# A change to a kernel

A Trainium2 kernel in raw Bass. Each change is traced through the code before it is run; then its result is given, and at the end why.

## The inputs

From the reference program:

~~~python
kernel_name = 'mk_gnn_resnorm_d4_gnn_r32_eda0b3'
~~~

The reference program's inputs, by name, type and shape:

~~~text
x: float32 [3125, 64]
src: int32 [100000]
dst: int32 [100000]
edge_attr_16: float32 [100000, 16]
edge_attr_64: float32 [100000, 64]
edge_attr_9: float32 [100000, 9]
edge_type_64: int32 [100000]
edge_weight1: float32 [100000, 1]
L0_gnn_W_l: float32 [64, 64]
L0_gnn_b_l: float32 [64]
L0_gnn_W_r: float32 [64, 64]
L0_gnn_b_r: float32 [64]
L0_gnn_W_e: float32 [16, 64]
L0_gnn_att: float32 [4, 16]
L0_gnn_bias: float32 [64]
L0_gnn_gamma: float32 [64]
L0_gnn_beta: float32 [64]
L1_gnn_Wq: float32 [64, 128]
L1_gnn_Cqk: float32 [64, 9, 128]
L1_gnn_Cv: float32 [64, 9, 128]
L1_gnn_k_w1: float32 [64, 64]
L1_gnn_k_b1: float32 [64]
L1_gnn_k_w2: float32 [64, 128]
L1_gnn_k_b2: float32 [128]
L1_gnn_v_w1: float32 [64, 64]
L1_gnn_v_b1: float32 [64]
L1_gnn_v_w2: float32 [64, 128]
L1_gnn_v_b2: float32 [128]
L1_gnn_W_out: float32 [128, 64]
L1_gnn_W_self: float32 [64, 64]
L1_gnn_gamma: float32 [64]
L1_gnn_beta: float32 [64]
L2_gnn_Wq: float32 [64, 64]
L2_gnn_bq: float32 [64]
L2_gnn_Wk: float32 [64, 64]
L2_gnn_bk: float32 [64]
L2_gnn_Wv: float32 [64, 64]
L2_gnn_bv: float32 [64]
L2_gnn_Wo: float32 [64, 64]
L2_gnn_bo: float32 [64]
L2_gnn_Wf: float32 [64, 64]
L2_gnn_bf: float32 [64]
L2_gnn_gamma: float32 [64]
L2_gnn_beta: float32 [64]
L3_gnn_basis: float32 [64, 64, 64]
L3_gnn_comp: float32 [64, 64]
L3_gnn_bias: float32 [64]
L3_gnn_res_w: float32 [64, 64]
L3_gnn_res_b: float32 [64]
L3_gnn_gamma: float32 [64]
L3_gnn_beta: float32 [64]
~~~

## The kernel

This version passes the check below. Parts that the changes do not touch are left out, as marked.

~~~python
import concourse.bass as bass
from concourse import mybir
from contextlib import ExitStack
F32 = mybir.dt.float32
I32 = mybir.dt.int32
BF16 = mybir.dt.bfloat16
F32R = mybir.dt.float32r
ALU = mybir.AluOpType
ACT = mybir.ActivationFunctionType
AX = mybir.AxisListType
NODES, EDGES, D = 3125, 100000, 64
P = 128
K = 25
NP = NODES // K
NPAD = P * K
C = 8
J = 784
NCH = J // C
EPAD = P * J
RELS = 64
SH = 9
CH = 16
HEADS = [4, 8, 4, 4]
SUMS = [68, 136, 68, 64]
ROW = [s + h for s, h in zip(SUMS, HEADS)]
NEG = -1.0e30
GROUPS = [(k, min(4, K - k)) for k in range(0, K, 4)]
# ... lines 28 to 37 left out
V_AT = {n: i * 64 for i, n in enumerate(V_NAMES)}
V_ALL = 64 * len(V_NAMES)
def graph_kernel(nc, x, dst_shifted, src, ea16, ea64t, ea9t, etype, ew, w64, we, cfix, w2, b1, b2, wout, vecs, basis,
# ... lines 41 to 48 left out
    rel_tab = dram("rel_tab", [NPAD * RELS, 64])
    scan_tabs = [dram(f"scan{l}", [EPAD, ROW[l]]) for l in range(4)]
    carry_tabs = [dram(f"carry{l}", [NPAD, ROW[l]]) for l in range(4)]
    relidx = dram("relidx", [P, J], I32)
    spread = dram("spread", [EPAD, 64])
# ... lines 54 to 56 left out
    def unique(name):
        uses[name] = uses.get(name, 0) + 1
        return name if uses[name] == 1 else f"{name}_{uses[name]}"
    top = ExitStack()
    with top:
        def sb(name, shape, dt=F32, ctx=top):
            return ctx.enter_context(nc.sbuf_tensor(unique(name), shape, dt))
        X = sb("X", [P, K, D])
# ... lines 65 to 67 left out
        WO_T = sb("WO_T", [P, 64])
        RESW_T = sb("RESW_T", [64, 64])
        COMP_T = sb("COMP_T", [64, 64])
# ... lines 71 to 82 left out
        parked = top.enter_context(nc.semaphore("parked"))
# ... lines 84 to 88 left out
        def phase_semaphore(name):
            sem = nc.alloc_semaphore(unique(name))
# ... lines 91 to 96 left out
        def over_nodes(v, n=NP):
            return v[0:n, :].unsqueeze(1).to_broadcast([n, K, v.shape[1]])
# ... lines 99 to 121 left out
        def wait(eng, sem, value):
            if not isinstance(value, int) or value > 0:
                eng.wait_ge(sem, value)
                if eng is nc.sync and not isinstance(value, int):
                    eng.sem_inc(parked, 1)
        SEGS = 2 * P
        SEG = EPAD // SEGS
        KT = K + 1
        NULL = sb("NULL", [P, sum(ROW)], F32)
        blanks = ExitStack()
        ZERO = sb("ZERO", [P, 14 * 64], F32, blanks)
        BLANKS = J // 56
        spread_zeroed = top.enter_context(nc.semaphore("spread_zeroed"))
        carries_nulled = top.enter_context(nc.semaphore("carries_nulled"))
        segments = dst_shifted[0:EPAD].rearrange("(q s) -> q s", s=SEG)
        with ExitStack() as ctx:
            def s(name):
                return phase_semaphore(name)
            DSTX = sb("DSTX", [P, 2, J], I32, ctx)
            NEXT = sb("NEXT", [P, 2], I32, ctx)
            TYPES = sb("TYPES", [P, 2, J], I32, ctx)
            RIDX = sb("RIDX", [P, J], I32, ctx)
# ... lines 144 to 150 stand in the diff
            FB = ctx.enter_context(nc.psum_tensor(unique("FB"), [P, 512], F32))
            PR = [ctx.enter_context(nc.psum_tensor(unique(f"PR{b}"), [P, 512], F32)) for b in range(2)]
# ... lines 153 to 159 stand in the diff
            with nc.Block() as block:
                @block.sync
                def _(sp):
                    sp.dma_start(DSTX[:, 0, :], dst_shifted[1:1 + EPAD].rearrange("(p j) -> p j", j=J))\
# ... lines 164 to 171 left out
                    sp.dma_start(X[:, :, :], x.rearrange("(p k) f -> p k f", k=K)).then_inc(loaded, 16)
                    sp.dma_start(VEC[:, :], vecs.to_broadcast([P, V_ALL])).then_inc(loaded, 16)
                    sp.dma_start(WO_T[:, :], wout).then_inc(loaded, 16)
                    sp.wait_ge(zeroed, 1)
                    def blank_spread(pieces):
                        for a in pieces:
                            sp.dma_start(spread.rearrange("(p a m) f -> p a (m f)", a=BLANKS, m=56)[:, a, :]
                                         .rearrange("p (r f) -> p r f", r=4),
# ... lines 180 to 196 stand in the diff
                def _(pool):
                    nc.gpsimd.memset(ONES[:, :], 1.0).then_inc(consts, 1)
                    nc.gpsimd.memset(IDENT[:, :], 0.0).then_inc(consts, 1)
                    nc.gpsimd.iota(TH[:, :], [[1, KT]], base=0, channel_multiplier=K).then_inc(consts, 1)
                    pool.wait_ge(consts, 3)
                    nc.gpsimd.affine_select(out=IDENT[:, :], in_=IDENT[:, :], compare_op=ALU.not_equal, fill=1.0,
                                            base=0, pattern=[[-1, P]], channel_multiplier=1).then_inc(consts, 1)
                    nc.gpsimd.memset(ZERO[:, :], 0.0).then_inc(zeroed, 1)
                    for l in range(4):
                        at = sum(ROW[:l])
# ... lines 207 to 213 stand in the diff
                                in_offset=bass.IndirectOffsetOnAxis(ap=AT_SEG[:, k:k + 1], axis=0),
                            ).then_inc(seg_in[part], 16)
                @block.vector
                def _(v):
                    st = Steps(v, dve)
                    v.wait_ge(dst_in, 48)
                    st.then(nc.vector.tensor_copy(FIRSTS[:, :],
                                                  DSTX[:, 1, :].rearrange("p (c s) -> p c s", s=SEG)[:, :, 0]))
                    v.wait_ge(consts, 4)
                    nc.vector.tensor_tensor(FD[:, :, :], IDENT[:, :].unsqueeze(2).to_broadcast([P, P, 2]),
# ... lines 224 to 235 stand in the diff
                          .then_inc(seg_known, 1)
                    st.do(nc.vector.tensor_tensor(SAME[:, :], DSTX[:, 0, :], DSTX[:, 1, :], ALU.is_equal))
                    st.do(nc.vector.tensor_tensor(ST[:, 5, 0:1], DSTX[:, 0, 0:1], DSTX[:, 0, J - 1:J],
                                                  ALU.is_equal))
# ... lines 240 to 244 left out
                    nc.vector.scalar_tensor_tensor(out=RIDX[:, :], in0=TYPES[:, 0, :], scalar=float(RELS),
                                                   in1=TYPES[:, 1, :], op0=ALU.mult, op1=ALU.add)\
                      .then_inc(ridx_ready, 1)
                    for part, (k0, k1) in enumerate(PARTS):
                        v.wait_ge(seg_in[part], 16 * (k1 - k0))
                        below = CMP[:, 0:(k1 - k0) * SEG].rearrange("p (k q) -> p k q", q=SEG)
                        st.then(nc.vector.tensor_tensor(below, GS[:, k0:k1, :],
                                                        TH[:, k0:k1].unsqueeze(2).to_broadcast([P, k1 - k0, SEG]),
                                                        ALU.is_lt))
                        st.then(nc.vector.tensor_reduce(ST[:, 1, k0:k1], below, AX.X, ALU.add))
                    st.then(nc.vector.scalar_tensor_tensor(out=ST[:, 2, :], in0=ST[:, 0, :], scalar=float(SEG),
                                                           in1=ST[:, 1, :], op0=ALU.mult, op1=ALU.add))
                    st.do(nc.vector.tensor_tensor(HAS[:, :], ST[:, 2, 1:KT], ST[:, 2, 0:K], ALU.is_gt))
                    st.do(nc.vector.tensor_scalar(END_AT[:, :], ST[:, 2, 1:KT], -float(SEG + 2), 0.0, ALU.add,
# ... lines 259 to 261 left out
                    st.then(nc.vector.scalar_tensor_tensor(out=ST[:, 3, 0:K], in0=ST[:, 2, 0:K],
                                                           scalar=-float(EPAD + SEG + 1), in1=HAS[:, :],
# ... lines 264 to 271 left out
                    for n in range(2):
                        v.wait_ge(tposed, n + 1)
                        nc.vector.tensor_copy((RESW_T, COMP_T)[n][:, :], PR[n][0:64, 0:64]).then_inc(t_copied, 1)
                @block.tensor
                def _(pe):
                    pe.wait_ge(diagonal, 1)
                    nc.tensor.matmul(FB[:, 0:SEGS], ONES[:, :], FD[:, :, :].rearrange("p q c -> p (q c)"),
                                     start=True, stop=True).then_inc(firsts_out, 1)
# ... lines 280 to 286 stand in the diff
                def s(name):
                    return phase_semaphore(name)
                XT = sb("XT", [64, NPAD], F32, ctx)
# ... lines 290 to 295 stand in the diff
                with nc.Block() as block:
                    @block.tensor
                    def _(pe):
                        for g, (k0, m) in enumerate(GROUPS):
                            if g >= 2:
                                pe.wait_ge(t_copied, g - 1)
                            for c in range(m):
                                last = nc.tensor.transpose(PT[g % 2][0:64, c * P:(c + 1) * P], X[:, k0 + c, :],
                                                           IDENT[:, :])
                            last.then_inc(t_done, 1)
                        for u, (k0, m) in enumerate(units):
                            pe.wait_ge(t_copied, min((k0 + m - 1) // 4 + 1, len(GROUPS)))
                            if u >= 4:
                                pe.wait_ge(m_copied, u - 3)
                            for c in range(m):
                                last = nc.tensor.matmul(PO[u % 4][:, c * n_out:(c + 1) * n_out],
# ... lines 312 to 323 stand in the diff
                            v.wait_ge(m_done, u + 1)
                            nc.vector.tensor_tensor(
                                TAB[:, k0:k0 + m, :],
                                PO[u % 4][:, 0:m * n_out].rearrange("p (k n) -> p k n", k=m),
                                biases.unsqueeze(1).to_broadcast([P, m, n_out]), ALU.add).then_inc(m_copied, 1)
                        if keep is not None:
# ... lines 330 to 335 stand in the diff
                            pool.wait_ge(spread_zeroed, 16 * BLANKS)
                            for k in range(K):
                                pool.wait_ge(m_copied, k // per + 1)
                                pool.indirect_dma_start(
                                    out=spread_tab, in_=TAB[0:NP, k, spread_at:spread_at + width], in_offset=None,
# ... lines 341 to 344 left out
                    def _(sp):
                        for tab, at, width in tables:
                            if at is None:
# ... lines 348 to 353 stand in the diff
                            sp.wait_ge(m_copied, ready)
                            k1 = min(ready * per, K)
                            for tab, at, width in made:
                                sp.dma_start(tab.rearrange("(p k) f -> p k f", k=K)[:, k0:k1, :],
                                             TAB[:, k0:k1, at:at + width]).then_inc(stored, 16)
                            k0 = k1
# ... lines 360 to 416 stand in the diff
                                pe.wait_ge(res_copied, r - 1)
                            for c, k in enumerate(ks):
# ... lines 419 to 446 stand in the diff
                            if k >= 2 and g == 0:
# ... lines 448 to 465 stand in the diff
                            nc.vector.tensor_tensor(
                                KEEP[:, 8 * r:8 * r + m, :], PT[r % 2][:, 0:m * 64].rearrange("p (k n) -> p k n", k=m),
                                vec("res_b").unsqueeze(1).to_broadcast([P, m, 64]), ALU.add).then_inc(res_copied, 1)
# ... lines 469 to 485 stand in the diff
                            sp.dma_start(rel_v[k, :, :], YS[k % 2][:, :]).then_inc(stored[k % 2], 16)
                        sp.wait_ge(stored[0], 16 * ((K + 1) // 2))
                        sp.wait_ge(stored[1], 16 * (K // 2))
# ... lines 489 to 492 left out
        class Edges:
            def __init__(self, ctx, layer, tables, indices):
                self.layer, self.tables, self.indices = layer, tables, indices
                self.H, self.R = HEADS[layer], SUMS[layer]
                self.FE = self.H * CH
                self.weights = self.R > self.FE
# ... lines 499 to 503 left out
                self.G = [self.pair(f"G{g}", [P, C, w]) for g, (_, w, _) in enumerate(tables)]
                if layer == 0:
                    turns = ctx.enter_context(nc.psum_tensor(unique("TURNS"), [P, 1024], F32))
# ... lines 507 to 518 left out
                self.idx_in, self.attr_in, self.stored = (
                    [self.sem(f"{name}{b}") for b in range(2)] for name in ("idx_in", "attr_in", "stored"))
                self.rows_in = [[self.sem(f"rows{g}_in{b}") for b in range(2)] for g in range(len(tables))]
# ... lines 522 to 525 left out
                if layer in (0, 2):
# ... lines 527 to 529 left out
                    else:
                        self.XI = [self.wide(f"XI{b}", 64) for b in range(2)]
                        rows_and_factors = ctx.enter_context(nc.psum_tensor(unique("XE"), [P, 1024], F32))
# ... lines 533 to 545 left out
            def wide(self, name, rows):
                two_banks = self.ctx.enter_context(nc.psum_tensor(unique(name), [P, 1024], F32))
                return two_banks[:, 0:rows * (1 + C)].rearrange("p (r j) -> p r j", j=1 + C)
            def bank(self, name):
                return self.ctx.enter_context(nc.psum_tensor(unique(name), [P, 512], F32))
# ... lines 551 to 563 left out
            def load_spread(self, sp, t, n, b, first):
                if not first:
                    wait(sp, self.raw_turned, t - 1)
                sp.dma_start(self.RAW[b][:, :, :], row_view(spread, t)).then_inc(self.raw_in[b], 16)
            def turn(self, act, t, n, b, first):
                wait(act, self.raw_in[b], (n + 1) * 16)
                if not first:
                    if self.layer == 0:
                        wait(act, self.expanded, t)
                        wait(act, self.scanned, t - 1)
                    else:
                        wait(act, self.expanded, t - 1)
                nc.scalar.activation(self.XI[b][:, :, 1:1 + C], self.RAW[b][:, :, :].rearrange("p j f -> p f j"),
                                     ACT.Copy).then_inc(self.raw_turned, 1)
                if self.layer == 2:
                    self.same_factors(act, t, b, first)
                else:
                    act.sem_inc(parked, 1)
                    nc.scalar.activation(self.HOLD[b][:, :, 1:1 + C],
                                         SAME[:, bass.ds(t * C, C)].unsqueeze(1).to_broadcast([P, 64, C]),
                                         ACT.Copy).then_inc(self.held, 1)
            def expand(self, v, t, n, b, first):
                st = Steps(v, self.x_steps, t)
                if first:
                    wait(v, self.first_in, 16)
                    before_ = self.FIRST[:, :].unsqueeze(2)
# ... lines 590 to 603 left out
            def gathers(self, pool):
                def step(t, n, b, first, last):
# ... lines 606 to 612 left out
                    for c in range(C):
                        for g, (tab, _, which) in enumerate(self.tables):
# ... lines 615 to 619 left out
            def load_indices(self, sp, t, n, b, first):
                if not first:
                    for g in range(len(self.tables)):
# ... lines 623 to 626 left out
            def maxima(self, v, st, t, n, b, first):
# ... lines 628 to 637 left out
                st.do(nc_v.tensor_tensor(self.ARG[:, 0, :, :], MS[b][:, 0:H, 0:C], MS[b][:, 0:H, 1:1 + C],
                                         ALU.subtract))
                st.then(nc_v.tensor_tensor(self.ARG[:, 1, :, :], self.LG[:, :, 1:1 + C], MS[b][:, 0:H, 1:1 + C],
                                           ALU.subtract))
                nc_v.tensor_tensor(self.ARG[:, 0, :, :], self.ARG[:, 0, :, :], self.BR[:, :, 1:1 + C], ALU.add)\
                    .then_inc(self.args_ready, 1)
            def breaks(self, st, t):
                st.do(nc.vector.tensor_scalar(self.BR[:, :, 1:1 + C],
                                              BREAK[:, bass.ds(t * C, C)].unsqueeze(1)
                                              .to_broadcast([P, self.H, C]), 1.0, None, ALU.mult))
            def sums(self, v, t, n, b, first, rows, weight=None):
                H, FE, R = self.H, self.FE, self.R
                st = Steps(v, self.b_steps, t * (2 + (self.weights and self.layer > 0)))
# ... lines 651 to 653 left out
                if weight is None:
                    w = self.EX[b][:, 1, :, :].unsqueeze(2).to_broadcast([P, H, CH, C])
# ... lines 656 to 663 left out
                else:
                    st.do(nc.vector.tensor_tensor(self.MSG[:, :, 1:1 + C], rows.rearrange("p j f -> p f j"),
                                                  weight.unsqueeze(1).to_broadcast([P, FE, C]), ALU.mult))
# ... lines 667 to 679 left out
            def factors(self, act, t, n, b, first):
# ... lines 681 to 685 left out
                if self.running_max:
# ... lines 687 to 690 left out
                    nc.scalar.activation(self.DEC[b][:, 0:FE, 1:1 + C].rearrange("p (h c) j -> p h c j", c=CH),
                                         decay.unsqueeze(2).to_broadcast([P, H, CH, C]), ACT.Copy)\
                      .then_inc(self.decays_ready, 1)
                    nc.scalar.activation(self.DEC[b][:, FE:R, 1:1 + C], decay, ACT.Copy)\
# ... lines 695 to 701 left out
            def same_factors(self, act, t, b, first):
# ... lines 703 to 705 left out
                nc.scalar.activation(self.DEC[b][:, :, 1:1 + C],
                                     SAME[:, bass.ds(t * C, C)].unsqueeze(1).to_broadcast([P, self.R, C]),
                                     ACT.Copy)\
                  .then_inc(self.decays_ready, 1)
            def store_rows(self, act, t, n, b, early):
                R, H = self.R, self.H
                wait(act, self.scanned, t + 1)
                if not early:
                    wait(act, self.stored[b], n * 16)
                nc.scalar.activation(self.OUT[b][:, :, 0:R], SC[b][:, 0:R, 1:1 + C].rearrange("p r j -> p j r"),
                                     ACT.Copy).then_inc(self.copied_out, 1)
                if self.running_max:
                    nc.scalar.activation(self.OUT[b][:, :, R:R + H],
                                         MS[b][:, 0:H, 1:1 + C].rearrange("p r j -> p j r"), ACT.Copy)\
                      .then_inc(self.copied_out, 1)
                wait(act, self.copied_out, (t + 1) * self.n_copies())
                act.dma_start(row_view(scan_tabs[self.layer], t), self.OUT[b][:, :, :])\
                   .then_inc(self.stored[b], 16)
            def drain_stores(self, act):
                for b in range(2):
                    wait(act, self.stored[b], NCH // 2 * 16)
        def edges_0(src_ap):
            with ExitStack() as ctx:
# ... lines 729 to 739 left out
                TR, PROJ = e.bank("TR"), e.bank("PROJ")
                HID = [e.bank("HID0"), e.bank("HID1")]
                WK = [e.bank("WK0"), e.bank("WK1")]
# ... lines 743 to 751 left out
                with nc.Block() as block:
                    @block.sync
                    def _(sp):
# ... lines 755 to 764 left out
                        for i, row in enumerate((B2HI, B2LO)):
# ... lines 766 to 772 left out
                        def step(t, n, b, first, last):
# ... lines 774 to 776 left out
                                wait(sp, attr_t, t - 1)
                            sp.dma_start(ATTR[b][:, :, :], row_view(ea16, t)).then_inc(e.attr_in[b], 16)
                            if not first:
                                wait(sp, hidden, t * 2 - 2)
# ... lines 781 to 786 stand in the diff
                        store_weights(NCH - 3, NCH // 2 - 2, 1)
                        for b in range(2):
                            store_weights(NCH - 2 + b, NCH // 2 - 1, b)
# ... lines 790 to 854 left out
                    def _(act):
                        wait(act, e.ready, e.N_READY)
                        wait(act, w_in, 16 * 6)
                        def take_attributes(t, first):
# ... lines 859 to 861 left out
                            nc.scalar.activation(ATTR_T[:, :], TR[:, 0:P], ACT.Copy).then_inc(attr_c, 1)
# ... lines 863 to 869 left out
                        def take_weights(t, n, b, early):
                            if not early:
                                wait(act, wkv_stored[b], n * 16)
                            for cc in range(4):
                                wait(act, wkv_done, t * 4 + (cc + 1))
                                nc.scalar.activation(WKV[b][:, 2 * cc:2 * cc + 2, :].rearrange("p c n -> p (c n)"),
                                                     WK[cc % 2][:, :], ACT.Copy).then_inc(wkv_out, 1)
                        def step(t, n, b, first, last):
                            if first:
                                e.turn(act, 0, 0, 0, True)
                                take_attributes(0, True)
                                rectify(0, 0, True)
                            if not last:
                                e.turn(act, t + 1, n + b, 1 - b, False)
# ... lines 884 to 896 left out
                    def _(v):
# ... lines 898 to 900 left out
                        nc.vector.tensor_scalar(B2R[:, :, :], W2[:, :].unsqueeze(1).to_broadcast([P, 2, 256]), 0.0,
# ... lines 902 to 904 left out
                        nc.vector.tensor_tensor(B2LO[:, :], B2F[:, :], B2HI[:, :].bitcast(F32), ALU.subtract)\
                          .then_inc(b2_steps, 1)
                        def logits(t, n, b, first):
# ... lines 908 to 918 left out
                            st.then(nc.vector.tensor_tensor(T, T, vec("att").unsqueeze(1).to_broadcast([P, C, 64]),
# ... lines 920 to 922 left out
                            nc.vector.tensor_reduce(LG[:, :, 1:1 + C].rearrange("p h j -> p j h"),
                                                    T.rearrange("p j (h c) -> p j h c", c=CH), AX.X, ALU.add)\
# ... lines 925 to 1021 left out
        def edges_1(src_ap):
            with ExitStack() as ctx:
# ... lines 1024 to 1043 left out
                with nc.Block() as block:
# ... lines 1045 to 1104 left out
                    def _(pe):
                        wait(pe, w_in, 16 * 2)
                        wait(pe, cleared, 3)
                        def turn(t, n, b, first):
                            wait(pe, e.rows_in[0][b], (n + 1) * (16 * C))
                            if not first:
                                wait(pe, made, t * 2)
                            for c in range(C):
                                last = nc.tensor.transpose(
                                    XT[:, c * P:(c + 1) * P],
                                    e.G[0][b][:, c, :], IDENT[:, :])
                            last.then_inc(turned, 1)
# ... lines 1117 to 1244 left out
        def finish_layer(layer):
# ... lines 1246 to 1250 left out
            with ExitStack() as ctx:
                def s(name):
                    return phase_semaphore(name)
                def bank(name):
                    return ctx.enter_context(nc.psum_tensor(unique(name), [P, 512], F32))
# ... lines 1256 to 1270 left out
                PO = [bank("PO0"), bank("PO1")]
                dve, carried = s("dve"), s("carried")
                rows_in, carry_in, stored = s("rows_in"), s("carry_in"), s("stored")
# ... lines 1274 to 1283 left out
                with nc.Block() as block:
                    @block.gpsimd
                    def _(pool):
                        for k in range(K):
# ... lines 1288 to 1291 left out
                            if k == 12:
                                pool.wait_ge(carries_nulled, 16 * 4)
# ... lines 1294 to 1299 left out
                    def _(sp):
                        sp.wait_ge(carried, 16)
                        sp.dma_start(GC[:, :, :], tab.rearrange("(p k) f -> p k f", k=K)).then_inc(carry_in, 16)
                        if layer == 3:
                            sp.wait_ge(done, 1)
                            sp.dma_start(out.rearrange("(p k) f -> p k f", k=K), X[N, :, :]).then_inc(stored, 16)
                            sp.wait_ge(stored, 16)
                    @block.tensor
                    def _(pe):
# ... lines 1309 to 1317 left out
                        if project_agg:
                            weights = WO_T[:, :] if layer == 1 else wcol("Wo")
# ... lines 1320 to 1366 left out
                    def _(v):
# ... lines 1368 to 1370 left out
                        for g in range(groups):
# ... lines 1372 to 1375 left out
                            if layer < 2:
                                m = MS[1][:, 4 * g:4 * g + 4, C:C + 1]
                                st.do(nv.tensor_copy(LROW[:, 1, 0:64].rearrange("p (h c) -> p h c", c=CH),
                                                     m.to_broadcast([P, 4, CH])))
# ... lines 1380 to 1382 left out
                            st.do(nv.tensor_copy(LROW[:, 2, :], PASS[:, 0:1].to_broadcast([P, GR])))
# ... lines 1384 to 1391 left out
                            st.do(tt(CW[0:GR, 1, 1:P], CW[0:GR, 0, 0:P - 1], CW[0:GR, 0, 1:P], ALU.subtract))
                            st.do(tt(CW[0:GR, 2, :], CT[0:GR, 1, :], CW[0:GR, 0, :], ALU.subtract))
# ... lines 1394 to 1413 left out
                        st.then(tt(GN[N, :, R:WD], GN[N, :, R:WD], MX[N, :, :], ALU.subtract))
                        tt(GC[N, :, R:WD], GC[N, :, R:WD], MX[N, :, :], ALU.subtract).then_inc(merge_arg, 1)
                        v.wait_ge(merge_exp, 2)
                        for G in (GN, GC):
                            fac = G[N, :, R:WD]
                            st.do(tt(G[N, :, 0:FE].rearrange("p k (h c) -> p k h c", c=CH),
                                     G[N, :, 0:FE].rearrange("p k (h c) -> p k h c", c=CH),
                                     fac.unsqueeze(3).to_broadcast([NP, K, H, CH]), ALU.mult))
# ... lines 1422 to 1425 left out
                        st.then(tt(GN[N, :, 0:R], GN[N, :, 0:R],
                                   HAS[N, :].unsqueeze(2).to_broadcast([NP, K, R]), ALU.mult))
                        if has_weights:
# ... lines 1429 to 1432 left out
                            st.then(tt(agg, agg, MX[N, :, :].unsqueeze(3).to_broadcast([NP, K, H, CH]), ALU.mult))
                        if project_agg:
                            nv.tensor_scalar(SM[N, 7, 0:1], PASS[N, 0:1], 1.0, None, ALU.mult)\
                                .then_inc(agg_ready, 1)
                            for u, (k0, m) in enumerate(units):
                                v.wait_ge(agg_mm, u + 1)
                                tt(Y[N, k0:k0 + m, :], PO[u % 2][N, 0:m * 64].rearrange("p (k n) -> p k n", k=m),
                                   KEEP[N, k0:k0 + m, :], ALU.add).then_inc(agg_add, 1)
# ... lines 1441 to 1449 left out
                        def layer_norm(x_ap, turn):
                            st.then(nv.tensor_reduce(SN[N, 0, :], x_ap, AX.X, ALU.add))
                            st.then(nv.tensor_scalar(SN[N, 1, :], SN[N, 0, :], 1.0 / 64, None, ALU.mult))
                            st.then(tt(SQ[N, :, :], x_ap, SN[N, 1, :].unsqueeze(2).to_broadcast([NP, K, 64]),
                                       ALU.subtract))
                            st.then(tt(GC[N, :, 0:64], SQ[N, :, :], SQ[N, :, :], ALU.mult))
                            st.then(nv.tensor_reduce(SN[N, 3, :], GC[N, :, 0:64], AX.X, ALU.add))
                            nv.tensor_scalar(SN[N, 2, :], SN[N, 3, :], 1.0 / 64, 1e-5, ALU.mult, ALU.add)\
                                .then_inc(ln_var, 1)
                            v.wait_ge(ln_sd, turn)
                            st.then(nv.reciprocal(SN[N, 4, :], SN[N, 2, :]))
                            return SN[N, 4, :].unsqueeze(2).to_broadcast([NP, K, 64])
# ... lines 1462 to 1467 left out
                        else:
                            nv.tensor_reduce(SM[N, 0, :], Y[N, :, :].rearrange("p k f -> p f k"), AX.X, ALU.add)\
# ... lines 1470 to 1472 left out
                            st.then(tt(Y[N, :, :], Y[N, :, :], over_nodes(SM[:, 2, :]), ALU.subtract))
                            st.then(tt(SQ[N, :, :], Y[N, :, :], Y[N, :, :], ALU.mult))
                            nv.tensor_reduce(SM[N, 1, :], SQ[N, :, :].rearrange("p k f -> p f k"), AX.X, ALU.add)\
# ... lines 1476 to 1484 left out
                        if layer == 0:
                            tt(Y[N, :, :], Y[N, :, :], X[N, :, :], ALU.add).then_inc(gelu_in, 1)
                            v.wait_ge(gelu_out, 1)
                        st.then(tt(Y[N, :, :], Y[N, :, :], X[N, :, :], ALU.add))
                        rs = layer_norm(Y[N, :, :], 2 if layer == 2 else 1)
                        tt(X[N, :, :], SQ[N, :, :], rs, ALU.mult).then_inc(done, 1)
        end_phase()
        project(wcol("W_l", "W_r"), 128, vec("b_l", 2), [(xl_tab, 0, 64), (xr_tab, 64, 64)], None, 64)
        blanks.close()
# ... lines 1494 to 1498 left out
        project(wcol("Wq1", "W_self"), 192, vec("zero_q0", 3), [(q1_tab, 0, 128), (x1_tab, None, 128)], 128, 0,
                spread_q, 128)
        end_phase()
        edges_1(src)
# ... lines 1503 to 1516 stand in the diff
        finish_layer(3)
        end_phase()
_VECS = ["L0_gnn_b_l", "L0_gnn_b_r", None, None, None, "L2_gnn_bk", "L2_gnn_bv", "L2_gnn_bq", "L2_gnn_bf",
         "L0_gnn_att", "L0_gnn_bias", "L0_gnn_gamma", "L0_gnn_beta", "L1_gnn_gamma", "L1_gnn_beta", "L2_gnn_bo",
         "L2_gnn_gamma", "L2_gnn_beta", "L3_gnn_bias", "L3_gnn_res_b", "L3_gnn_gamma", "L3_gnn_beta"]
def kernel(**inputs):
# ... lines 1523 to 1533 left out
    arrays = {
# ... lines 1535 to 1552 left out
        "vecs": np.concatenate([np.zeros(64, f32) if n is None else a[n].reshape(64) for n in _VECS])
                .reshape(1, V_ALL),
        "basis": a["L3_gnn_basis"],
# ... lines 1556 to 1566 left out
~~~

## The check

Each version is built for the chip and then run in the instruction-level simulator with its race detector on. The run must end, and the outputs must be finite and agree with the reference within bounds. A version can fail by a data race, a semaphore race, a deadlock, NaN or inf, wrong values, a read of memory that it has not written, or a refusal by the build. The simulator fills memory that was never written with NaN and refuses most reads of bytes that still belong to an earlier tile.

## Change 1, to the kernel above

~~~diff
--- before.py
+++ after.py
@@ -144,7 +144,7 @@
             TH = sb("TH", [P, KT], I32, ctx)
             FIRSTS = sb("FIRSTS", [P, 2], F32, ctx)
             FD = sb("FD", [P, P, 2], F32, ctx)
-            CMP = sb("CMP", [P, SEGS * 13], F32, ctx)
+            CMP = sb("CMP", [P, max(SEGS, SEG) * 7], F32, ctx)
             AT_SEG = sb("AT_SEG", [P, KT], I32, ctx)
             GS = sb("GS", [P, KT, SEG], I32, ctx)
             ST = sb("ST", [P, 6, KT], F32, ctx)
@@ -153,7 +153,8 @@
             loaded, dst_in, types_in = s("loaded"), s("dst_in"), s("types_in")
             consts, dve, diagonal, firsts_out = s("consts"), s("dve"), s("diagonal"), s("firsts_out")
             seg_known, ridx_ready, ridx_out = s("seg_known"), s("ridx_ready"), s("ridx_out")
-            PARTS = [(0, 7), (7, 13), (13, 20), (20, KT)]
+            PARTS = [(0, 7), (7, 13), (13, 20), (20, 24), (24, KT)]
+            SEARCH = [(0, 7), (7, 13), (13, 20), (20, KT)]
             seg_in = [s(f"seg_in{i}") for i in range(len(PARTS))]
             zeroed, nulled = s("zeroed"), s("nulled")
             tposed, t_copied = s("tposed"), s("t_copied")
@@ -180,17 +181,13 @@
                                          ZERO[:, :].unsqueeze(1).to_broadcast([P, 4, 14 * 64]))\
                               .then_inc(spread_zeroed, 16)
                     blank_spread(range(3))
+                    sp.wait_ge(ridx_ready, 1)
+                    sp.dma_start(relidx, RIDX[:, :]).then_inc(ridx_out, 16)
                     for part, (k0, k1) in enumerate(PARTS):
                         sp.wait_ge(seg_in[part], 16 * (k1 - k0))
                         blank_spread(range(3 + 2 * part, 5 + 2 * part))
                     blank_spread(range(3 + 2 * len(PARTS), BLANKS))
                     sp.wait_ge(nulled, 8)
-                    for l in range(4):
-                        sp.dma_start(carry_tabs[l].rearrange("(p k) f -> p k f", k=K),
-                                     NULL[:, sum(ROW[:l]):sum(ROW[:l + 1])].unsqueeze(1)
-                                     .to_broadcast([P, K, ROW[l]])).then_inc(carries_nulled, 16)
-                    sp.wait_ge(ridx_ready, 1)
-                    sp.dma_start(relidx, RIDX[:, :]).then_inc(ridx_out, 16)
                     sp.wait_ge(ridx_out, 16)
                     sp.wait_ge(loaded, 64)
                 @block.gpsimd
@@ -207,7 +204,7 @@
                         nc.gpsimd.memset(NULL[:, at:at + SUMS[l]], 0.0).then_inc(nulled, 1)
                         nc.gpsimd.memset(NULL[:, at + SUMS[l]:at + ROW[l]], NEG).then_inc(nulled, 1)
                     for part, (k0, k1) in enumerate(PARTS):
-                        pool.wait_ge(seg_known, part // 2 + 1)
+                        pool.wait_ge(seg_known, min(part, len(SEARCH) - 1) + 1)
                         for k in range(k0, k1):
                             pool.indirect_dma_start(
                                 out=GS[:, k, :], out_offset=None, in_=segments,
@@ -224,12 +221,12 @@
                                             FIRSTS[:, :].unsqueeze(1).to_broadcast([P, P, 2]), ALU.mult)\
                       .then_inc(diagonal, 1)
                     v.wait_ge(firsts_out, 1)
-                    for half in range(2):
-                        ks = slice(13 * half, 13 * half + 13)
-                        below = CMP[:, 0:13 * SEGS].rearrange("p (k q) -> p k q", q=SEGS)
+                    for k0, k1 in SEARCH:
+                        ks, n = slice(k0, k1), k1 - k0
+                        below = CMP[:, 0:n * SEGS].rearrange("p (k q) -> p k q", q=SEGS)
                         st.then(nc.vector.tensor_tensor(below,
-                                                        FB[:, 0:SEGS].unsqueeze(1).to_broadcast([P, 13, SEGS]),
-                                                        TH[:, ks].unsqueeze(2).to_broadcast([P, 13, SEGS]),
+                                                        FB[:, 0:SEGS].unsqueeze(1).to_broadcast([P, n, SEGS]),
+                                                        TH[:, ks].unsqueeze(2).to_broadcast([P, n, SEGS]),
                                                         ALU.is_lt))
                         st.then(nc.vector.tensor_reduce(ST[:, 0, ks], below, AX.X, ALU.add))
                         nc.vector.tensor_scalar(AT_SEG[:, ks], ST[:, 0, ks], -1.0, None, ALU.add)\
@@ -280,7 +277,7 @@
                     pe.wait_ge(loaded, 64)
                     nc.tensor.transpose(PR[0][0:64, 0:64], wcol("res_w"), IDENT[0:64, 0:64]).then_inc(tposed, 1)
                     nc.tensor.transpose(PR[1][0:64, 0:64], wcol("comp"), IDENT[0:64, 0:64]).then_inc(tposed, 1)
-        def project(weights, n_out, biases, tables, keep, spread_at=None, spread_tab=spread, width=64):
+        def project(weights, n_out, biases, tables, keep, spread_at=None, spread_tab=spread, width=64, relations=None):
             per = 512 // n_out
             units = [(k, min(per, K - k)) for k in range(0, K, per)]
             with ExitStack() as ctx:
@@ -290,6 +287,11 @@
                 TAB = sb("TAB", [P, K, n_out], F32, ctx)
                 PT = [ctx.enter_context(nc.psum_tensor(unique(f"PT{b}"), [P, 512], F32)) for b in range(2)]
                 PO = [ctx.enter_context(nc.psum_tensor(unique(f"PO{b}"), [P, 512], F32)) for b in range(4)]
+                if relations is not None:
+                    whi_all, wlo_all = relations
+                    BASIS = sb("BASIS", [64, P, 64], F32, ctx)
+                    PW = [ctx.enter_context(nc.psum_tensor(unique(f"PW{b}"), [P, 512], F32)) for b in range(2)]
+                    basis_in, rel_w, rel_hi, rel_lo = s("basis_in"), s("rel_w"), s("rel_hi"), s("rel_lo")
                 scattered = s("scattered")
                 t_done, t_copied, m_done, m_copied, stored = (s("t_done"), s("t_copied"), s("m_done"),
                                                               s("m_copied"), s("stored"))
@@ -312,12 +314,28 @@
                                                         XT[:, (k0 + c) * P:(k0 + c + 1) * P], weights,
                                                         start=True, stop=True)
                             last.then_inc(m_done, 1)
+                        if relations is not None:
+                            pe.wait_ge(basis_in, 32)
+                            for g in range(8):
+                                if g >= 2:
+                                    pe.wait_ge(rel_lo, g - 1)
+                                for o in range(8):
+                                    last = nc.tensor.matmul(PW[g % 2][:, o * 64:o * 64 + 64],
+                                                            BASIS[:, :, 8 * g + o], COMP_T[:, :],
+                                                            start=True, stop=True)
+                                last.then_inc(rel_w, 1)
                     @block.scalar
                     def _(act):
                         for g, (k0, m) in enumerate(GROUPS):
                             act.wait_ge(t_done, g + 1)
                             nc.scalar.activation(XT[:, k0 * P:(k0 + m) * P], PT[g % 2][0:64, 0:m * P], ACT.Copy)\
                               .then_inc(t_copied, 1)
+                        if relations is not None:
+                            for g in range(8):
+                                act.wait_ge(rel_w, g + 1)
+                                nc.scalar.activation(whi_all[:, :, 8 * g:8 * g + 8],
+                                                     PW[g % 2][:, :].rearrange("i (o r) -> i r o", o=8), ACT.Copy)\
+                                  .then_inc(rel_hi, 1)
                     @block.vector
                     def _(v):
                         for u, (k0, m) in enumerate(units):
@@ -330,6 +348,13 @@
                             v.wait_ge(m_copied, len(units))
                             nc.vector.tensor_copy(KEEP[:, :, :], TAB[:, :, keep:keep + 64])\
                               .then_inc(m_copied, 1)
+                        if relations is not None:
+                            for g in range(8):
+                                v.wait_ge(rel_hi, g + 1)
+                                nc.vector.tensor_tensor(wlo_all[:, :, 8 * g:8 * g + 8],
+                                                        PW[g % 2][:, :].rearrange("i (o r) -> i r o", o=8),
+                                                        whi_all[:, :, 8 * g:8 * g + 8].bitcast(F32),
+                                                        ALU.subtract).then_inc(rel_lo, 1)
                     @block.gpsimd
                     def _(pool):
                         if spread_at is not None:
@@ -348,6 +373,9 @@
                                 for copy in range(0, width, 64):
                                     sp.dma_start(tab.rearrange("(p k) f -> p k f", k=K)[:, :, copy:copy + 64],
                                                  X[:, :, :]).then_inc(stored, 16)
+                        if relations is not None:
+                            for a in range(2):
+                                sp.dma_start(BASIS[:, 64 * a:64 * a + 64, :], basis).then_inc(basis_in, 16)
                         made = [(tab, at, width) for tab, at, width in tables if at is not None]
                         k0 = 0
                         for ready in (len(units) // 2, len(units)):
@@ -360,57 +388,63 @@
                         copies = sum(width // 64 for _, at, width in tables if at is None)
                         sp.wait_ge(stored, 16 * (copies + 2 * len(made)))
                         sp.wait_ge(spread_zeroed, 16 * BLANKS)
-        def project_relations():
+        def project_relations(WHI, WLO):
             with ExitStack() as ctx:
                 def s(name):
                     return phase_semaphore(name)
                 XT = sb("XT", [64, NPAD], F32, ctx)
                 XT2 = sb("XT2", [P, NPAD], F32R, ctx)
                 XX = sb("XX", [P, K, 2, 64], F32, ctx)
-                BASIS = sb("BASIS", [64, P, 64], F32, ctx)
-                doubled = s("doubled")
-                WHI = sb("WHI", [P, RELS, 64], F32R, ctx)
-                WLO = sb("WLO", [P, RELS, 64], F32R, ctx)
                 YS = [sb(f"YS{b}", [P, RELS * 64], F32, ctx) for b in range(2)]
                 PT = [ctx.enter_context(nc.psum_tensor(unique(f"PT{b}"), [P, 512], F32)) for b in range(2)]
                 PO = [ctx.enter_context(nc.psum_tensor(unique(f"PO{b}"), [P, 512], F32)) for b in range(6)]
-                t_done, t_copied, t_split, m_done = s("t_done"), s("t_copied"), s("t_split"), s("m_done")
-                act_copied, dve_copied = s("act_copied"), s("dve_copied")
+                first_doubled, doubled = s("first_doubled"), s("doubled")
+                t_done, t_copied, t_high, t_split = s("t_done"), s("t_copied"), s("t_high"), s("t_split")
+                m_done, act_copied, dve_copied = s("m_done"), s("act_copied"), s("dve_copied")
                 stored = [s("stored0"), s("stored1")]
                 res_done, res_copied = s("res_done"), s("res_copied")
-                basis_in, rel_w, rel_hi, rel_lo = s("basis_in"), s("rel_w"), s("rel_hi"), s("rel_lo")
                 rel_v = rel_tab.rearrange("(p k r) f -> k p (r f)", k=K, r=RELS)
                 whi, wlo = (w[:, :, :].rearrange("i r o -> i (r o)") for w in (WHI, WLO))
-                def by_relation(bank):
-                    return bank[:, :].rearrange("i (o r) -> i r o", o=8)
+                TURN_AT = {4 * g + 2: g + 2 for g in range(len(GROUPS) - 2)}
                 with nc.Block() as block:
                     @block.gpsimd
                     def _(pool):
-                        for a in range(2):
-                            nc.gpsimd.tensor_copy(XX[:, :, a, :], X[:, :, :]).then_inc(doubled, 1)
+                        for k0, m in GROUPS[1:]:
+                            nc.gpsimd.tensor_copy(XX[:, k0:k0 + m, 0, :], X[:, k0:k0 + m, :]).then_inc(doubled, 1)
+                            nc.gpsimd.tensor_copy(XX[:, k0:k0 + m, 1, :], X[:, k0:k0 + m, :]).then_inc(doubled, 1)
                     @block.tensor
                     def _(pe):
-                        pe.wait_ge(doubled, 2)
-                        for g, (k0, m) in enumerate(GROUPS):
+                        def turn(g):
+                            k0, m = GROUPS[g]
+                            if g == 0:
+                                pe.wait_ge(first_doubled, 2)
+                            else:
+                                pe.wait_ge(doubled, 2 * g)
                             if g >= 2:
                                 pe.wait_ge(t_split, g - 1)
-                                pe.wait_ge(t_copied, 2 * g - 2)
+                                pe.wait_ge(t_copied, g - 1)
                             for c in range(m):
                                 last = nc.tensor.transpose(
                                     PT[g % 2][:, c * P:(c + 1) * P],
                                     XX[:, k0 + c, :, :].rearrange("p a f -> p (a f)"), IDENT[:, :])
                             last.then_inc(t_done, 1)
-                        pe.wait_ge(basis_in, 32)
-                        for g in range(8):
-                            if g >= 4:
-                                pe.wait_ge(rel_lo, g - 3)
-                            for o in range(8):
-                                last = nc.tensor.matmul(
-                                    PO[g % 4][:, o * 64:o * 64 + 64],
-                                    BASIS[:, :, 8 * g + o], COMP_T[:, :],
-                                    start=True, stop=True)
-                            last.then_inc(rel_w, 1)
-                        pe.wait_ge(t_split, len(GROUPS))
+                        turn(0)
+                        turn(1)
+                        for u in range(K * 8):
+                            k, g = u // 8, u % 8
+                            if g == 0:
+                                if k % 4 == 0:
+                                    pe.wait_ge(t_split, k // 4 + 1)
+                                if k in TURN_AT:
+                                    turn(TURN_AT[k])
+                            if u >= 6:
+                                w = u - 6
+                                pe.wait_ge(act_copied if w % 2 == 0 else dve_copied, w // 2 + 1)
+                            for n, w in enumerate((whi, wlo)):
+                                last = nc.tensor.matmul(PO[u % 6][:, :], XT2[:, k * P:(k + 1) * P],
+                                                        w[:, g * 512:(g + 1) * 512], start=(n == 0), stop=(n == 1))
+                            last.then_inc(m_done, 1)
+                        pe.wait_ge(t_copied, len(GROUPS))
                         for r in range(4):
                             ks = range(8 * r, min(8 * r + 8, K))
                             if r >= 2:
@@ -419,28 +453,17 @@
                                 last = nc.tensor.matmul(PT[r % 2][:, c * 64:c * 64 + 64], XT[:, k * P:(k + 1) * P],
                                                         RESW_T[:, :], start=True, stop=True)
                             last.then_inc(res_done, 1)
-                        pe.wait_ge(rel_lo, 8)
-                        for u in range(K * 8):
-                            k, g = u // 8, u % 8
-                            if u >= 6:
-                                w = u - 6
-                                pe.wait_ge(act_copied if w % 2 == 0 else dve_copied, w // 2 + 1)
-                            for n, w in enumerate((whi, wlo)):
-                                last = nc.tensor.matmul(PO[u % 6][:, :], XT2[:, k * P:(k + 1) * P],
-                                                        w[:, g * 512:(g + 1) * 512], start=(n == 0), stop=(n == 1))
-                            last.then_inc(m_done, 1)
                     @block.scalar
                     def _(act):
-                        for g, (k0, m) in enumerate(GROUPS):
+                        def high(g):
+                            k0, m = GROUPS[g]
                             act.wait_ge(t_done, g + 1)
+                            nc.scalar.activation(XT2[:, k0 * P:(k0 + m) * P], PT[g % 2][:, 0:m * P], ACT.Copy)\
+                              .then_inc(t_high, 1)
                             nc.scalar.activation(XT[:, k0 * P:(k0 + m) * P], PT[g % 2][0:64, 0:m * P], ACT.Copy)\
                               .then_inc(t_copied, 1)
-                            nc.scalar.activation(XT2[:, k0 * P:(k0 + m) * P], PT[g % 2][:, 0:m * P], ACT.Copy)\
-                              .then_inc(t_copied, 1)
-                        for g in range(8):
-                            act.wait_ge(rel_w, g + 1)
-                            nc.scalar.activation(WHI[:, :, 8 * g:8 * g + 8], by_relation(PO[g % 4]), ACT.Copy)\
-                              .then_inc(rel_hi, 1)
+                        high(0)
+                        high(1)
                         for u in range(0, K * 8, 2):
                             k, g = u // 8, u % 8
                             act.wait_ge(m_done, u + 1)
@@ -448,18 +471,29 @@
                                 act.wait_ge(stored[k % 2], 16 * (k // 2))
                             nc.scalar.activation(YS[k % 2][:, g * 512:(g + 1) * 512], PO[u % 6][:, :], ACT.Copy)\
                               .then_inc(act_copied, 1)
+                            if g == 2 and k in TURN_AT:
+                                high(TURN_AT[k])
                     @block.vector
                     def _(v):
-                        for g, (k0, m) in enumerate(GROUPS):
-                            v.wait_ge(t_copied, 2 * g + 2)
+                        def split(g):
+                            k0, m = GROUPS[g]
+                            v.wait_ge(t_high, g + 1)
                             lo = XT2[64:128, k0 * P:(k0 + m) * P]
                             nc.vector.tensor_tensor(lo, PT[g % 2][64:128, 0:m * P], lo.bitcast(F32),
                                                     ALU.subtract).then_inc(t_split, 1)
-                        for g in range(8):
-                            v.wait_ge(rel_hi, g + 1)
-                            nc.vector.tensor_tensor(WLO[:, :, 8 * g:8 * g + 8], by_relation(PO[g % 4]),
-                                                    WHI[:, :, 8 * g:8 * g + 8].bitcast(F32),
-                                                    ALU.subtract).then_inc(rel_lo, 1)
+                        for a in range(2):
+                            nc.vector.tensor_copy(XX[:, 0:4, a, :], X[:, 0:4, :]).then_inc(first_doubled, 1)
+                        split(0)
+                        split(1)
+                        for u in range(1, K * 8, 2):
+                            k, g = u // 8, u % 8
+                            v.wait_ge(m_done, u + 1)
+                            if k >= 2 and g == 1:
+                                v.wait_ge(stored[k % 2], 16 * (k // 2))
+                            nc.vector.tensor_copy(YS[k % 2][:, g * 512:(g + 1) * 512], PO[u % 6][:, :])\
+                              .then_inc(dve_copied, 1)
+                            if g == 5 and k in TURN_AT:
+                                split(TURN_AT[k])
                         for r in range(4):
                             m = min(8 * r + 8, K) - 8 * r
                             v.wait_ge(res_done, r + 1)
@@ -469,17 +503,8 @@
                         v.wait_ge(res_copied, 4)
                         nc.vector.tensor_scalar(KEEP[:, :, :], KEEP[:, :, :], 0.0, None, ALU.max)\
                           .then_inc(res_copied, 1)
-                        for u in range(1, K * 8, 2):
-                            k, g = u // 8, u % 8
-                            v.wait_ge(m_done, u + 1)
-                            if k >= 2 and g == 1:
-                                v.wait_ge(stored[k % 2], 16 * (k // 2))
-                            nc.vector.tensor_copy(YS[k % 2][:, g * 512:(g + 1) * 512], PO[u % 6][:, :])\
-                              .then_inc(dve_copied, 1)
                     @block.sync
                     def _(sp):
-                        for a in range(2):
-                            sp.dma_start(BASIS[:, 64 * a:64 * a + 64, :], basis).then_inc(basis_in, 16)
                         for k in range(K):
                             sp.wait_ge(act_copied, 4 * k + 4)
                             sp.wait_ge(dve_copied, 4 * k + 4)
@@ -781,6 +806,11 @@
                             sp.dma_start(EAT[b][:, :], ea64t[bass.ds(t, 1), :, :].rearrange("a p n -> p (a n)"))\
                               .then_inc(eat_in[b], 16)
                             sp.dma_start(row_view(spread_q, t), ZQ[:, :, :]).then_inc(spread_q_zeroed, 16)
+                            if t % 8 == 0 and 0 < t <= 32:
+                                l = t // 8 - 1
+                                sp.dma_start(carry_tabs[l].rearrange("(p k) f -> p k f", k=K),
+                                             NULL[:, sum(ROW[:l]):sum(ROW[:l + 1])].unsqueeze(1)
+                                             .to_broadcast([P, K, ROW[l]])).then_inc(carries_nulled, 16)
                             if not isinstance(t, int) or t >= 3:
                                 store_weights(t - 3, n - 1 - (1 - b), 1 - b)
                         all_chunks(step)
@@ -1503,14 +1533,18 @@
         end_phase()
         finish_layer(1)
         end_phase()
+        rel_weights = ExitStack()
+        WHI = sb("WHI", [P, RELS, 64], F32R, rel_weights)
+        WLO = sb("WLO", [P, RELS, 64], F32R, rel_weights)
         project(wcol("Wk", "Wf"), 256, vec("bk", 4), [(kv_tab, 0, 128), (q2_tab, 128, 64)], 192,
-                128)
+                128, relations=(WHI, WLO))
         end_phase()
         edges_2(src)
         end_phase()
         finish_layer(2)
         end_phase()
-        project_relations()
+        project_relations(WHI, WLO)
+        rel_weights.close()
         end_phase()
         edges_3()
         end_phase()
~~~

### Trace

1. The hunks in order.
- CMP becomes [P, max(SEGS, SEG)*7].
- PARTS gets five entries, and SEARCH is new with four.
- On sync, the relidx store moves ahead of the blanking loop, and the four `carry_tabs` stores leave.
- The pool wait on `seg_known` changes, and the vector search runs over SEARCH.
- `project` gains `relations`: BASIS, PW0/PW1, `basis_in`, `rel_w`, `rel_hi`, `rel_lo`, plus loops on PE, scalar, vector and sync.
- `project_relations` takes WHI and WLO, drops BASIS, splits the doubling of X between vector and pool, adds `t_high`, interleaves transposes with the 200 matmul units, and moves the residual products to the end.
- The `edges_0` sync step issues the carry stores at t = 8, 16, 24, 32.
- WHI and WLO are allocated before the layer-2 `project`.

2. CMP: EPAD = 128*784 = 100352, SEGS = 256, SEG = 392, so CMP holds 2744 words. The search needs at most 7*256 = 1792. The later count needs 7*392 = 2744 at parts 0 and 2, which fits exactly. The other parts have 6, 4 and 2 columns.

3. `seg_known` rises once per SEARCH entry, to 4. The pool waits for 1, 2, 3, 4, 4. Parts 3 and 4 (k 20..25) both read AT_SEG columns written by SEARCH entry (20, 26). All 26 columns are covered. CMP is overwritten only after `st.then` on the reduce; the body of Steps is left out, but the calls keep their form.

4. Blanking: range(3) gives 0..2, five parts give 3..12, and range(13, 14) gives 13. That makes 14 stores, matching `16 * BLANKS`.

5. Could the earlier `sp.wait_ge(ridx_ready, 1)` close a cycle? The printed vector path to that increment needs `dst_in`, `consts` and `firsts_out`. PE gives `firsts_out` before its `loaded` wait. The `seg_in` waits come after `ridx_ready` on vector, so no printed edge leads back to the moved blanking. The store still has its `ridx_out` wait.

6. Relation weights in `project`: PT 2 + PO 4 + PW 2 = 8 banks. `project_relations` already takes eight, so no top-level tensor holds one. The matmul has K = 64, stationary BASIS[:, :, 8g+o] of 128 columns, moving COMP_T of 64 columns; eight outputs fill 512 words, one bank. COMP_T was written in the first phase.

7. PW reuse: g = 2 waits `rel_lo` 1, g = 7 waits 6, so group g-2 has been subtracted. Vector waits `rel_hi` g+1 before reading the same bank as scalar, so one `rel_lo` covers both readers. `basis_in` reaches 32 from two loads into disjoint halves, and PE waits for 32. Scalar and vector reach these loops after their ordinary work, whose producers precede the PE loop too. No cycle appears.

8. Do WHI and WLO stay intact? They occupy 2*16384 = 32768 bytes per partition and stay open on `rel_weights` through `edges_2` and `finish_layer(2)`, closing after `project_relations`. The next allocations follow `end_phase()`. The allocations of `edges_2` are left out, so that total cannot be formed. In `project_relations` BASIS (32 KiB) goes and WHI/WLO stay, so the demand falls.

9. Doubling: vector writes XX[:, 0:4] with two increments of `first_doubled`. Pool writes groups 1..6 with two increments each, and `turn(g)` waits `doubled` 2g, up to 12. Each group's two halves are therefore written before its transpose.

10. Scalar `high(g)` first writes XT2 and raises `t_high`, then reads PT[0:64] for XT. Vector `split(g)` may now read PT[64:128] at that same moment. Is this a bank collision? The Trainium skill's PSUM page says collisions are per bank and 32-partition quadrant, with different quadrants of one bank measured clean. Scalar uses quadrants 0-1 and vector 2-3, so the quadrant boundary separates them. The in-place XT2 half is ordered by `t_high`. Both vector inputs start at partition 64.

11. TURN_AT = {2:2, 6:3, 10:4, 14:5, 18:6}. At k = 2 PE waits `t_split` 1 and `t_copied` 1 before reusing PT[0]. Scalar runs `high(2)` after u = 18 and vector `split(2)` after u = 21. PE issues turn(2) before u = 16, so `t_done` 3 arrives independently of those copies. PE needs `t_split` 3 only at k = 8. The last case is `turn(6)` at k = 18, with its split needed at k = 24. This progresses.

12. PO reuse: u = 6 waits `act_copied` 1, u = 7 waits `dve_copied` 1, and u = 199 (w = 193) waits `dve_copied` 97. Each names the reader of the same bank. YS reuse at k = 2 waits `stored[0]` 16.

13. Residuals: the old waits sat before the matmul units. Now r = 0 reuses PT[0] after group 6: `t_split` 7 was awaited at k = 24, and `pe.wait_ge(t_copied, len(GROUPS))` gives the XT reads. r = 2 and 3 wait `res_copied` 1 and 2. Vector reaches this loop after its last copy, with no wait pointing backwards.

14. Carry stores: NULL belongs to `top`, and sync retains `sp.wait_ge(nulled, 8)`. Four stores give 64, awaited in `finish_layer` at k == 12. Is `t` an int in this step? The neighbouring line `if not isinstance(t, int) or t >= 3` allows a symbolic t, for which `t % 8 == 0` and `carry_tabs[l]` would not work as a build-time choice. `all_chunks` is left out. It is called with `step` alone, without an engine, which fits a plain Python loop over 98 chunks. With ints, t = 8, 16, 24, 32 give l = 0..3. The printed lines do not establish a fault.

15. Weighing: pools, banks and counts close. The riskiest new access is the scalar/vector sharing of PT, closed by the disjoint halves `[0:64]` and `[64:128]`. The largest remaining doubt is the type of t in step 14, then space in `edges_2`. The forecast is that the version passes.

Verdict before the run: it passes the check (chance of passing: 71 in 100).

### Result

The version passed the check. It also gave the right result on a Trainium2 chip.

## Why change 1 passed

A near version failed with a semaphore race:

~~~text
SemaphoreRace: PE (I-12890) waits for semaphore $103 doubled >= 2, which can be met by Pool (I-12875) (incremented it to 1), Pool (I-12876) (incremented it to 2) and also by Pool (I-12875) (incremented it to 1), Pool (I-12876) (incremented it to 2), Pool (I-12877) (incremented it to 4), Pool (I-12878) (incremented it to 6), Pool (I-12879) (incremented it to 7), Pool (I-12880) (incremented it to 8), Pool (I-12881) (incremented it to 9), Pool (I-12882) (incremented it to 10), Pool (I-12883) (incremented it to 11): on hardware the wait may pass after either.
~~~

From that version to this one:

~~~diff
--- before.py
+++ after.py
@@ -399,6 +399,6 @@
                 PT = [ctx.enter_context(nc.psum_tensor(unique(f"PT{b}"), [P, 512], F32)) for b in range(2)]
                 PO = [ctx.enter_context(nc.psum_tensor(unique(f"PO{b}"), [P, 512], F32)) for b in range(6)]
-                doubled, t_done, t_copied, t_high, t_split = (s("doubled"), s("t_done"), s("t_copied"), s("t_high"),
-                                                              s("t_split"))
+                first_doubled, doubled = s("first_doubled"), s("doubled")
+                t_done, t_copied, t_high, t_split = s("t_done"), s("t_copied"), s("t_high"), s("t_split")
                 m_done, act_copied, dve_copied = s("m_done"), s("act_copied"), s("dve_copied")
                 stored = [s("stored0"), s("stored1")]
@@ -417,5 +417,8 @@
                         def turn(g):
                             k0, m = GROUPS[g]
-                            pe.wait_ge(doubled, 2 * g + 2)
+                            if g == 0:
+                                pe.wait_ge(first_doubled, 2)
+                            else:
+                                pe.wait_ge(doubled, 2 * g)
                             if g >= 2:
                                 pe.wait_ge(t_split, g - 1)
@@ -480,5 +483,5 @@
                                                     ALU.subtract).then_inc(t_split, 1)
                         for a in range(2):
-                            nc.vector.tensor_copy(XX[:, 0:4, a, :], X[:, 0:4, :]).then_inc(doubled, 1)
+                            nc.vector.tensor_copy(XX[:, 0:4, a, :], X[:, 0:4, :]).then_inc(first_doubled, 1)
                         split(0)
                         split(1)
~~~

The easiest place to break is the doubling of X, now split over two engines. Vector copies `XX[:, 0:4, a, :]`, Pool copies the groups of `GROUPS[1:]`, and nothing orders the two. PE must know whose copies are finished. `pe.wait_ge(first_doubled, 2)` counts only vector's two copies. `pe.wait_ge(doubled, 2 * g)` counts only Pool's, in order, from 2 at g = 1 to 12 at g = 6.

In the near version both engines incremented `doubled`, and PE waited `2 * g + 2`, so 2 at g = 0. The message names Pool I-12875 and I-12876 bringing `doubled` to 1 and 2. Those are likely the copies of group 1, so `turn(0)` could transpose columns 0 to 3 of `XX` before vector wrote them. The listed values jump from 2 to 4 and from 4 to 6; the missing 3 and 5 are likely vector's two increments. At g = 1 to 5 the total still does not tell which engine contributed, but vector adds at most two, so `2 * g + 2` implies at least `2 * g` from Pool; the data is exposed at `turn(0)`.

The rule, that one wait must not be satisfiable by different unordered increments, comes from the message. That engines are ordered only through semaphores comes from the Trainium skill's architecture overview.

The trace in hindsight. The forecast was right. Step 9 decided it: it matched vector's two increments to `first_doubled` and Pool's twelve to `doubled`, up to 12 at g = 6, though it never asked what one shared counter would do. The counts recomputed hold, among them 2744 words, 14 blanking stores, 32768 bytes and `dve_copied` 97. Step 14 rested on the left-out `all_chunks`, step 8 on the left-out allocations of `edges_2`, and step 3 on the left-out body of `Steps`. The pass settles the type of `t`, the space and the absence of a deadlock for this version. The run on the chip gave the right result, which agrees with step 10's disjoint quadrants of PT.

To carry over. When a copy loop is split between two unordered engines, check that each consumer's wait counts one engine's increments only, or that every increment it does not count is ordered after the wait or after the increments it counts. Otherwise a total on a shared semaphore does not show which engine's data is ready.
